# A change to a kernel

A Trainium2 kernel in raw Bass. Each change is traced through the code before it is run; then its result is given, and at the end why.

## The inputs

From the reference program:

~~~python
kernel_name = 'mk_rec_standalone_d1_rec_r8_e3acd2'
_drawn_inputs = setup_inputs
def setup_inputs(seed: int=0):
    np.random.seed(seed)
    _w = jnp.asarray
    def _rec_inputs():
        import jax
        import jax.numpy as jnp
        _rk = jax.random.key(seed)
        r_x0 = -0.000292821 + 1.00034 * jax.random.normal(jax.random.fold_in(_rk, 1), (512, 32, 64), jnp.float32)
        return r_x0
    r_x0 = _rec_inputs()
    def _L0_rec_setup():
        import jax, jax.numpy as jnp
        import numpy as np
        BATCH, FIELD, EMB = (256, 32, 64)
        LAYER_SIZES = [64, 64, 64]
        OUT_DIM = 1
        FINAL_DIM = sum(LAYER_SIZES)
        def _cin_layer(W, b, xk, x0):
            return jnp.einsum('ohm,bhd,bmd->bod', W, xk, x0) + b[None, :, None]
        key = jax.random.key(seed)
        ks = jax.random.split(key, 10)
        inp = {'x0': jax.random.normal(ks[0], (BATCH, FIELD, EMB), dtype=jnp.float32), 'W1': jax.random.normal(ks[1], (LAYER_SIZES[0], FIELD, FIELD), dtype=jnp.float32) * 0.05, 'b1': jax.random.normal(ks[2], (LAYER_SIZES[0],), dtype=jnp.float32) * 0.05, 'W2': jax.random.normal(ks[3], (LAYER_SIZES[1], LAYER_SIZES[0], FIELD), dtype=jnp.float32) * 0.05, 'b2': jax.random.normal(ks[4], (LAYER_SIZES[1],), dtype=jnp.float32) * 0.05, 'W3': jax.random.normal(ks[5], (LAYER_SIZES[2], LAYER_SIZES[1], FIELD), dtype=jnp.float32) * 0.05, 'b3': jax.random.normal(ks[6], (LAYER_SIZES[2],), dtype=jnp.float32) * 0.05, 'W_out': jax.random.normal(ks[7], (FINAL_DIM, OUT_DIM), dtype=jnp.float32) * 0.05, 'b_out': jax.random.normal(ks[8], (OUT_DIM,), dtype=jnp.float32) * 0.05}
        return inp
    _L0_rec_all = _L0_rec_setup()
    _L0_rec_in = {k: v for k, v in _L0_rec_all.items() if k in ('W1', 'b1', 'W2', 'b2', 'W3', 'b3', 'W_out', 'b_out')}
    del _L0_rec_all
    return {'r_x0': r_x0, 'L0_rec_W1': _L0_rec_in['W1'], 'L0_rec_b1': _L0_rec_in['b1'], 'L0_rec_W2': _L0_rec_in['W2'], 'L0_rec_b2': _L0_rec_in['b2'], 'L0_rec_W3': _L0_rec_in['W3'], 'L0_rec_b3': _L0_rec_in['b3'], 'L0_rec_W_out': _L0_rec_in['W_out'], 'L0_rec_b_out': _L0_rec_in['b_out']}
def setup_inputs(seed=0):
    import zlib
    import numpy as np
    out = dict(_drawn_inputs(seed))
    spreads = {}
    factors = {'L0_rec_b2': 6.441}
    for name, (base, spread) in spreads.items():
        noise = np.random.default_rng([zlib.crc32(name.encode()), seed]).standard_normal(out[name].shape)
        drawn = base * np.exp(spread * noise) if base else spread * noise
        out[name] = jnp.asarray(drawn.astype(out[name].dtype))
    for name, factor in factors.items():
        out[name] = (out[name] * factor).astype(out[name].dtype)
    return out
~~~

## The kernel

This version passes the check below. Lines that stand in the diff are not repeated here, as marked.

~~~python
from contextlib import ExitStack
import numpy as np
import concourse.bass as bass
from concourse import mybir
F32 = mybir.dt.float32
F32R = mybir.dt.float32r
ALU = mybir.AluOpType
ACT = mybir.ActivationFunctionType
AX_X = mybir.AxisListType.X
P = 128
FIELDS = 32
UNITS = 64
# ... lines 13 to 34 stand in the diff
    HALVES = COLS // BANK
    GRANULES = BATCH // (QUADS * BJ)
# ... lines 37 to 42 stand in the diff
            return ctx.enter_context(nc.sbuf_tensor(name, shape, dt))
# ... lines 44 to 79 stand in the diff
        beta_pick = sb("beta_pick", [P, QUADS])
        b23 = sb("b23", [P, P])
# ... lines 82 to 91 stand in the diff
        def diagonals(t):
            return t.rearrange("p (m c) -> p c m", c=DIAG)
        w3_in, w2_in, w1_in, consts_in = sem("w3_in"), sem("w2_in"), sem("w1_in"), sem("consts_in")
        cols_in, cols_late_in, rolls_read, low_zero = sem("cols_in"), sem("cols_late_in"), sem("rolls_in"), sem("low_zero")
        v_done, v_copied, g_done, g_copied = sem("v_done"), sem("v_copied"), sem("g_done"), sem("g_copied")
# ... lines 97 to 110 stand in the diff
            sem("beta_ready"), sem("tail_ready"), sem("y_done"), sem("y_ready"), sem("y_out"))
        def over_granules(engine, body):
            body(0, True, False)
# ... lines 114 to 120 stand in the diff
            return x_all[:, bass.ds(G * COLS, COLS)]
        block = ctx.enter_context(nc.Block())
        @block.sync
        def _(sp):
            x_dram = x.rearrange("(G j g) m d -> G (g m) j d", j=BJ, g=QUADS)
            def load_x(G):
                sp.dma_start(x_cols(G).rearrange("p (j d) -> p j d", d=EMB),
# ... lines 128 to 153 stand in the diff
            sp.wait_ge(y_out, 16)
        @block.gpsimd
        def _(pool):
            pool.dma_start(picks[:].rearrange("p a b -> p (a b)"), picks_in).then_inc(cols_late_in, 16)
            pool.dma_start(cols[0:UNITS, 3:4], b2.rearrange("(p o) -> p o", o=1)).then_inc(cols_late_in, 16)
            pool.dma_start(cols[UNITS:P, 3:4], b3.rearrange("(p o) -> p o", o=1)).then_inc(cols_late_in, 16)
            pool.dma_start(cols[:, 4:5], W_out[UNITS:3 * UNITS, :]).then_inc(cols_late_in, 16)
            pool.dma_start(cols[:, 5:6], b_out.rearrange("(p o) -> p o", o=1).to_broadcast((P, 1))).then_inc(cols_late_in, 16)
# ... lines 162 to 172 stand in the diff
                    lows(QUADS * G + g, g % 2, first and g < 2)
            over_granules(pool, granule)
        @block.scalar
        def _(act):
            act.dma_start(w3_col[UNITS:P, :], W_out[2 * UNITS:3 * UNITS, :]).then_inc(cols_in, 16)
            act.dma_start(v_w2[:, FIELDS:FIELDS + 1], W_out[UNITS:2 * UNITS, :]).then_inc(cols_in, 16)
            act.dma_start(w2_sb, W2.rearrange("o h m -> o (h m)")).then_inc(w2_in, 16)
            act.dma_start(rows64(wg)[0:UNITS, :, 0:FIELDS], W1).then_inc(w1_in, 16)
            def x_high(G, first):
                act.wait_ge(x_in, 16 * G + 16)
                if not first:
# ... lines 184 to 218 stand in the diff
                    rows64(wg)[UNITS:P, 16 * part:16 * (part + 1), 0:FIELDS].rearrange("p (a b) c -> p a b c", a=2),
                    g_psum[:, 2 * part:2 * part + 2, :, 0:FIELDS], ACT.Copy).then_inc(g_copied, 1)
                if part == 0:
                    highs(0, 0, AB, True)
            act.wait_ge(g_copied, 2)
            act.wait_ge(w1_in, 16)
            nc.scalar.activation(rows64(wgt)[:, :, FIELDS:FIELDS + FIELDS // 2],
# ... lines 226 to 241 stand in the diff
                        highs(c + 1, (g + 1) % 2, AB, first and g == 0)
# ... lines 243 to 250 stand in the diff
                act.wait_ge(half_done, h + 1)
                nc.scalar.activation(q_sb[0:UNITS, 1, h * BANK:(h + 1) * BANK], acc[UNITS:P, 2 + h, :],
                                     ACT.Identity, bias=cols[UNITS:P, 0:1]).then_inc(q_ready, 1)
        @block.vector
# ... lines 255 to 293 stand in the diff
                    dve.wait_ge(summed, 2 * G + pair_slot)
                nc.vector.scalar_tensor_tensor(
                    out=hq[UNITS * s:UNITS * (s + 1), pair_slot, :],
                    in0=acc[0:UNITS, 2 * s:2 * s + 2, :].rearrange("p a b -> p (a b)"), scalar=cols[0:UNITS, 0:1],
                    in1=q_sb[0:UNITS, s, :], op0=ALU.add, op1=ALU.mult).then_inc(hq_done, 1)
            def sum_hq(G, pair_slot):
                dve.wait_ge(hq_done, QUADS * G + 2 * pair_slot + 2)
                nc.vector.tensor_reduce(hq_sum[:, pair_slot, bass.ds(G * BJ, BJ)],
                                        hq[:, pair_slot, :].rearrange("p (j d) -> p j d", d=EMB),
# ... lines 303 to 311 stand in the diff
            nc.vector.tensor_copy(v_rep[:], acc[0:UNITS, 0, 0:FIELDS].unsqueeze(1).to_broadcast((UNITS, QUADS, FIELDS))
                                  ).then_inc(v_copied, 1)
            monomials(0, 0, 0, AB, True)
            monomials(0, 0, 0, AC, True)
            monomials(0, 0, 0, BC, True)
            dve.wait_ge(g_copied, 2)
            for k in range(2):
                nc.vector.tensor_copy(low[UNITS:P, k, :].rearrange("p (a b) -> p a b", a=G_BANKS),
                                      g_psum[:, :, :, FIELDS]).then_inc(low_done, 1)
            dve.wait_ge(w1_in, 16)
            nc.vector.tensor_copy(rows64(wg)[:, :, FIELDS:FIELDS + FIELDS // 2],
                                  rows64(wg)[:, :, 0:FIELDS // 2]).then_inc(wg_doubled, 1)
            nc.vector.tensor_copy(rows64(wgt)[:, :, 0:FIELDS],
                                  rows64(wg)[:, :, 0:FIELDS].rearrange("p r m -> p m r")).then_inc(wg_doubled, 1)
            dve.wait_ge(wg_doubled, 2)
            dve.wait_ge(wgt_done, 1)
# ... lines 328 to 354 stand in the diff
            nc.vector.tensor_scalar(beta_pick[:], picks[:, 2, :], beta[:, 0:1], None, ALU.mult).then_inc(tail_ready, 1)
            nc.vector.tensor_copy(b23[:], cols[:, 3:4].to_broadcast((P, P))).then_inc(tail_ready, 1)
            nc.vector.tensor_scalar(w23[:], cols[:, 4:5].to_broadcast((P, QUADS)), float(EMB), None, ALU.mult).then_inc(tail_ready, 1)
            def granule(G, first, last):
                for g in range(QUADS):
                    c = QUADS * G + g
# ... lines 361 to 375 stand in the diff
                        else:
                            sum_hq(G - 1, 1)
                    if g == 0 and not last:
                        x_low(G + 1)
                    if g == 1 and not last:
                        sq_low(G + 1)
                    if g == 3:
                        sum_x(G)
            over_granules(dve, granule)
            for h in range(HALVES):
                cut = slice(h * BANK, (h + 1) * BANK)
                dve.wait_ge(q_ready, CHUNKS + h)
                if h == 0:
                    dve.wait_ge(summed, 2 * GRANULES - 1)
                nc.vector.scalar_tensor_tensor(
                    out=hq[UNITS:P, 1, cut], in0=acc[0:UNITS, 2 + h, :], scalar=cols[0:UNITS, 0:1],
                    in1=q_sb[0:UNITS, 1, cut], op0=ALU.add, op1=ALU.mult).then_inc(hq_done, 1)
                dve.wait_ge(hq_done, CHUNKS + h)
                at = (GRANULES - 1) * BJ + h * BJ // HALVES
# ... lines 395 to 401 stand in the diff
            pe.wait_ge(cols_in, 32)
            w3_v = w3_sb.rearrange("p (h m) -> p m h", m=FIELDS)
            w2_v = w2_sb.rearrange("p (h m) -> p m h", m=FIELDS)
            for m in range(FIELDS):
                mm = nc.tensor.matmul(acc[0:UNITS, 0, m:m + 1], w3_v[:, m, :], w3_col[UNITS:P, :], start=True, stop=True)
            mm.then_inc(v_done, 1)
            def g_and_l(fields):
                for m in fields:
                    at = (m % G_FIELDS) * (FIELDS + 1)
                    mm = nc.tensor.matmul(acc[UNITS:P, m // G_FIELDS, at:at + FIELDS + 1], w2_v[:, m, :], v_w2[:],
# ... lines 412 to 470 stand in the diff
                    c, s = QUADS * G + g, g % 2
                    nG, ng = (G, g + 1) if g < QUADS - 1 else (G + 1, 0)
                    def out(h):
                        return acc[:, 2 * s + h, :]
# ... lines 475 to 481 stand in the diff
                        cut = stack[:, g, h * BANK:(h + 1) * BANK]
                        nc.tensor.matmul(out(h), low_hi[:], cut, start=True, stop=False)
                        mm = nc.tensor.matmul(out(h), low_lo[:], cut, start=False, stop=False)
                    mm.then_inc(stack_used, 1)
                    roll(c + 1, nG, ng, C, False)
                    for t in range(TILES):
# ... lines 488 to 513 stand in the diff
            nc.tensor.matmul(out, hq_sum[:, 0, :], picks[:, 0, :], start=False, stop=False)
            pe.wait_ge(summed, 2 * GRANULES + 1)
            nc.tensor.matmul(out, hq_sum[:, 1, :], picks[:, 1, :], start=False, stop=True).then_inc(y_done, 1)
def kernel(r_x0, L0_rec_W1, L0_rec_b1, L0_rec_W2, L0_rec_b2, L0_rec_W3, L0_rec_b3, L0_rec_W_out, L0_rec_b_out):
    import concourse.bacc as bacc
    from concourse.bass_utils import run_bass_kernel_spmd
# ... lines 520 to 526 stand in the diff
    build(nc, *args, y)
    result = run_bass_kernel_spmd(nc, [arrays], core_ids=[0])
    return result.results[0]["y"]
~~~

## The check

Each version is built for the chip and then run in the instruction-level simulator with its race detector on. The run must end, and the outputs must be finite and agree with the reference within bounds. A version can fail by a data race, a semaphore race, a deadlock, NaN or inf, wrong values, a read of memory that it has not written, or a refusal by the build. The simulator fills memory that was never written with NaN and refuses most reads of bytes that still belong to an earlier tile.

## Change 1, to the kernel above

~~~diff
--- before.py
+++ after.py
@@ -13,22 +13,24 @@
 QUADS = P // FIELDS
 ROLLS = ((1, 2, 3, 4), (6, 9, 11, 14), (12, 13, 15, 16))
 B, C, D = range(3)
-AB, AC, BC, AD = range(4)
+AB, AC, DD, BC = range(4)
 TILES = 4
-SPLIT = 3
+PRODUCTS = (AB, AC, BC)
+TURN = {t: n + 1 for n, t in enumerate(PRODUCTS)}
 BANK = 512
 def constants():
-    eye = np.eye(P, dtype=np.float32)
     row, col = np.arange(P)[:, None], np.arange(P)[None, :]
-    rolls = [
-        (row < 2 * FIELDS) & (row % FIELDS == (col % FIELDS + np.array(roll)[col // FIELDS]) % FIELDS)
-        for roll in ROLLS
-    ]
+    own = row % FIELDS == col % FIELDS
+    rolled_c, rolled_d = (row % FIELDS == (col % FIELDS + np.array(ROLLS[i])[col // FIELDS]) % FIELDS for i in (C, D))
+    is_x = row < 2 * FIELDS
+    rolls = np.concatenate([is_x & rolled_c, is_x & (own | rolled_d)], 1)
+    excess = -1.0 * (col >= 2 * FIELDS) * (own | rolled_d.T)
+    turns = np.concatenate([np.eye(P), np.eye(P) / 2, excess], 1)
     g = np.arange(QUADS)[None, :]
     half = row // UNITS
     picks = [(g // 2 == s) & (g % 2 == half) for s in range(2)] + [row // FIELDS == g]
-    return eye, np.concatenate(rolls, 1).astype(np.float32), np.concatenate(picks, 1).astype(np.float32)
-def build(nc, x, W1, b1, W2, b2, W3, b3, W_out, b_out, eye_in, rolls_in, picks_in, y):
+    return turns.astype(np.float32), rolls.astype(np.float32), np.concatenate(picks, 1).astype(np.float32)
+def build(nc, x, W1, b1, W2, b2, W3, b3, W_out, b_out, turns_in, rolls_in, picks_in, y):
     BATCH, _, EMB = x.shape
     BJ = 16
     COLS = BJ * EMB
@@ -37,6 +39,7 @@
     CHUNKS = GRANULES * QUADS
     MM = FIELDS * FIELDS
     HOM = UNITS * FIELDS
+    PAIRS = QUADS // 2
     KINDS = 4
     with ExitStack() as ctx:
         def sb(name, shape, dt=F32):
@@ -44,36 +47,32 @@
         def sem(name):
             return ctx.enter_context(nc.semaphore(name))
         acc = ctx.enter_context(nc.psum_tensor("acc", [P, 4, BANK], F32))
-        rolled = ctx.enter_context(nc.psum_tensor("rolled", [P, 4, BANK], F32))
+        rolled = ctx.enter_context(nc.psum_tensor("rolled", [P, 2, HALVES, BANK], F32))
         x_all = sb("x_all", [P, GRANULES * COLS])
         x_rep = sb("x_rep", [P, QUADS, COLS])
-        parts = sb("parts", [P, KINDS, COLS], F32R)
-        x_sq = sb("x_sq", [P, COLS])
+        b_rep = sb("b_rep", [P, QUADS, COLS])
+        parts = sb("parts", [P, KINDS, COLS])
         stack = sb("stack", [P, QUADS, COLS], F32R)
-        z = sb("z", [P, 2, TILES, COLS])
-        z_hi = sb("z_hi", [P, 2, SPLIT, COLS], F32R)
-        z_lo = sb("z_lo", [P, 2, SPLIT, COLS], F32R)
-        b_sb = sb("b_sb", [P, 2, COLS])
+        z = sb("z", [P, TILES, COLS])
+        z_hi = sb("z_hi", [P, 2, TILES, COLS], F32R)
+        z_lo = sb("z_lo", [P, 2, TILES, COLS], F32R)
         late = sb("late", [P, 4, COLS])
         hq = late[:, 0:2, :]
         q_sb = late[:, 2:4, :]
         hq_sum = sb("hq_sum", [P, 2, GRANULES * BJ])
         x_sum = sb("x_sum", [P, GRANULES * BJ])
-        eye = sb("eye", [P, P])
-        rolls_f = sb("rolls_f", [P, len(ROLLS), P])
-        rolls = sb("rolls", [P, len(ROLLS), P], F32R)
+        turns = sb("turns", [P, 3, P])
+        eye, eye_half, excess = (turns[:, i, :] for i in range(3))
+        rolls = sb("rolls", [P, 2, P], F32R)
         picks = sb("picks", [P, 3, QUADS])
         cols = sb("cols", [P, 8])
         w3_col = sb("w3_col", [P, 1])
         v_w2 = sb("v_w2", [UNITS, FIELDS + 1])
         v_rep = sb("v_rep", [UNITS, QUADS, FIELDS])
-        sym = sb("sym", [P, TILES, QUADS, FIELDS])
-        BC0, BC1 = ROLLS[C][0] - ROLLS[B][0], ROLLS[C][3] - ROLLS[B][3]
-        sym_bc = sb("sym_bc", [P, BC1 - BC0 + 1, 2 * FIELDS])
         low = sb("low", [P, KINDS, FIELDS])
-        w_hi = sb("w_hi", [P, SPLIT, P], F32R)
-        w_lo = sb("w_lo", [P, SPLIT, P], F32R)
-        w_full = sb("w_full", [P, TILES - SPLIT, P]) if SPLIT < TILES else None
+        w_hi = sb("w_hi", [P, TILES, P], F32R)
+        w_lo = sb("w_lo", [P, TILES, P], F32R)
+        w_dd = sb("w_dd", [P, P])
         low_hi = sb("low_hi", [P, P], F32R)
         low_lo = sb("low_lo", [P, P], F32R)
         beta = sb("beta", [P, 1])
@@ -82,10 +81,15 @@
         w23 = sb("w23", [P, QUADS])
         y_sb = sb("y_sb", [P, QUADS])
         DIAG = 2 * FIELDS + 1
-        setup = z[:, 1, :, :].rearrange("p a b -> p (a b)")
+        setup = x_all[:, 3 * COLS:]
         wg = setup[:, 0:FIELDS * DIAG]
         w2_sb = setup[0:UNITS, 2 * MM:4 * MM]
         w3_sb = setup[UNITS:P, 2 * MM:4 * MM]
+        sym = setup[:, 4 * MM:4 * MM + TILES * P].rearrange("p (t k m) -> p t k m", k=QUADS, m=FIELDS)
+        BC0, BC1 = ROLLS[C][0] - ROLLS[B][0], ROLLS[C][3] - ROLLS[B][3]
+        sym_bc = setup[:, 4 * MM + TILES * P:4 * MM + TILES * P + (BC1 - BC0 + 1) * 2 * FIELDS].rearrange(
+            "p (k m) -> p k m", m=2 * FIELDS)
+        rolls_f = parts[:, 3, 0:2 * P]
         wgt = late[:].rearrange("p a b -> p (a b)")[:, 0:FIELDS * DIAG]
         def rows64(t):
             return t[:, 0:2 * MM].rearrange("p (m c) -> p m c", c=2 * FIELDS)
@@ -97,14 +101,18 @@
         wg_doubled, wgt_done, sym_done, low_done = (
             sem("wg_doubled"), sem("wgt_done"), sem("sym_done"), sem("low_done"))
         table_in, half_done = sem("table_in"), sem("half_done")
-        turned, hi_done, weights_ready, rolls_ready = sem("turned"), sem("hi_done"), sem("weights_ready"), sem("rolls_ready")
+        dd_turned, dd_copied, turned, low_turned = sem("dd_turned"), sem("dd_copied"), sem("turned"), sem("low_turned")
+        hi_done, weights_ready, rolls_ready = sem("hi_done"), sem("weights_ready"), sem("rolls_ready")
         x_in = sem("x_in")
         x_hi_done, x_lo_done = sem("x_hi_done"), sem("x_lo_done")
         sq_done, sq_hi_done, sq_lo_done = sem("sq_done"), sem("sq_hi_done"), sem("sq_lo_done")
         stack_in = [sem(f"stack_in{g}") for g in range(QUADS)]
-        rep_in = [sem(f"rep_in{g}") for g in range(QUADS)]
-        roll_done, b_copied, z_done, hi_ready, lo_ready, z_used = (
-            sem("roll_done"), sem("b_copied"), sem("z_done"), sem("hi_ready"), sem("lo_ready"), sem("z_used"))
+        first_in = [sem(f"first_in{p}") for p in range(PAIRS)]
+        rep_in = [sem(f"rep_in{p}") for p in range(PAIRS)]
+        b_in = [sem(f"b_in{p}") for p in range(PAIRS)]
+        c_rolled, d_rolled, squared, z_done = sem("c_rolled"), sem("d_rolled"), sem("squared"), sem("z_done")
+        hi_ready, lo_ready, square_lo_ready, z_used = (
+            sem("hi_ready"), sem("lo_ready"), sem("square_lo_ready"), sem("z_used"))
         stack_used, q_ready, hq_done, summed, x_summed = (
             sem("stack_used"), sem("q_ready"), sem("hq_done"), sem("summed"), sem("x_summed"))
         beta_ready, tail_ready, y_done, y_ready, y_out = (
@@ -114,7 +122,6 @@
             with engine.Fori(1, GRANULES - 1) as G:
                 body(G, False, False)
             body(GRANULES - 1, False, True)
-        B_SLOT, C_SLOT, D_SLOT = (0, 2), (2, 0), (0, 2)
         G_BANKS, G_FIELDS = 4, FIELDS // 4
         g_psum = acc[UNITS:P, :, 0:G_FIELDS * (FIELDS + 1)].rearrange("p a (b c) -> p a b c", c=FIELDS + 1)
         def x_cols(G):
@@ -128,26 +135,62 @@
                              x_dram[bass.ds(G, 1)].rearrange("o p j d -> (o p) j d")).then_inc(x_in, 16)
             sp.dma_start(w3_sb, W3.rearrange("o h m -> o (h m)")).then_inc(w3_in, 16)
             load_x(0)
-            sp.dma_start(eye[:], eye_in).then_inc(consts_in, 16)
-            sp.dma_start(rolls_f[:].rearrange("p t c -> p (t c)"), rolls_in).then_inc(rolls_read, 16)
+            sp.dma_start(rolls_f, rolls_in).then_inc(rolls_read, 16)
+            sp.dma_start(turns[:].rearrange("p t c -> p (t c)"), turns_in).then_inc(consts_in, 16)
+            def first_quadrant(G, p, first):
+                if not first:
+                    sp.wait_ge(z_done, len(PRODUCTS) * (QUADS * (G - 1) + 2 * p + 1) + TURN[AC])
+                    sp.nop(nofuse=True)
+                for g in (2 * p, 2 * p + 1):
+                    sp.dma_start(x_rep[0:FIELDS, g, :],
+                                 x_all[FIELDS * g:FIELDS * (g + 1), bass.ds(G * COLS, COLS)]).then_inc(first_in[p], 16)
+            def other_quadrants(G, p):
+                sp.wait_ge(first_in[p], 32 * (G + 1))
+                sp.nop(nofuse=True)
+                pair = slice(2 * p, 2 * p + 2)
+                for k in range(1, QUADS):
+                    sp.dma_start(x_rep[FIELDS * k:FIELDS * (k + 1), pair, :], x_rep[0:FIELDS, pair, :]).then_inc(rep_in[p], 16)
+            def b_tiles(G, p, first):
+                if not first:
+                    sp.wait_ge(z_done, len(PRODUCTS) * (QUADS * (G - 1) + 2 * p + 2))
+                    sp.nop(nofuse=True)
+                sp.wait_ge(rep_in[p], 16 * (QUADS - 1) * (G + 1))
+                sp.nop(nofuse=True)
+                pair = slice(2 * p, 2 * p + 2)
+                for k, roll in enumerate(ROLLS[B]):
+                    sp.dma_start(b_rep[FIELDS * k:FIELDS * (k + 1), pair, :],
+                                 x_rep[roll:roll + FIELDS, pair, :]).then_inc(b_in[p], 16)
+            def stack_kinds(G, g, first):
+                if not first:
+                    sp.wait_ge(stack_used, QUADS * (G - 1) + g + 1)
+                    sp.nop(nofuse=True)
+                for k, ready in enumerate((x_hi_done, x_lo_done, sq_hi_done, sq_lo_done)):
+                    if g == 0:
+                        sp.wait_ge(ready, G + 1)
+                        sp.nop(nofuse=True)
+                    sp.dma_start(stack[FIELDS * k:FIELDS * (k + 1), g, :].bitcast(F32),
+                                 parts[FIELDS * g:FIELDS * (g + 1), k, :]).then_inc(stack_in[g], 16)
             def granule(G, first, last):
-                sp.wait_ge(x_in, 16 * G + 16)
-                for g in range(QUADS):
-                    if not first:
-                        sp.wait_ge(z_done, TILES * (QUADS * (G - 1) + g + 1))
-                    for k in range(QUADS):
-                        sp.dma_start(x_rep[FIELDS * k:FIELDS * (k + 1), g, :],
-                                     x_all[FIELDS * g:FIELDS * (g + 1), bass.ds(G * COLS, COLS)]).then_inc(rep_in[g], 16)
-                    if not first:
-                        sp.wait_ge(stack_used, QUADS * (G - 1) + g + 1)
-                        sp.nop(nofuse=True)
-                    for k, ready in enumerate((x_hi_done, x_lo_done, sq_hi_done, sq_lo_done)):
-                        if g == 0:
-                            sp.wait_ge(ready, G + 1)
-                        sp.dma_start(stack[FIELDS * k:FIELDS * (k + 1), g, :].bitcast(F32),
-                                     parts[FIELDS * g:FIELDS * (g + 1), k, :].bitcast(F32)).then_inc(stack_in[g], 16)
-                    if g == 0 and not last:
-                        load_x(G + 1)
+                if first:
+                    sp.wait_ge(x_in, 16)
+                    first_quadrant(G, 0, first)
+                    stack_kinds(G, 0, first)
+                other_quadrants(G, 0)
+                b_tiles(G, 0, first)
+                if not first:
+                    stack_kinds(G, 0, first)
+                if not last:
+                    load_x(G + 1)
+                stack_kinds(G, 1, first)
+                first_quadrant(G, 1, first)
+                stack_kinds(G, 2, first)
+                other_quadrants(G, 1)
+                stack_kinds(G, 3, first)
+                b_tiles(G, 1, first)
+                if not last:
+                    sp.wait_ge(x_in, 16 * (G + 2))
+                    sp.nop(nofuse=True)
+                    first_quadrant(G + 1, 0, False)
             over_granules(sp, granule)
             sp.wait_ge(y_ready, 1)
             sp.dma_start(y.rearrange("(p g) o -> p (g o)", g=QUADS), y_sb[:]).then_inc(y_out, 16)
@@ -162,11 +205,11 @@
             pool.dma_start(cols[0:UNITS, 0:1], b1.rearrange("(p o) -> p o", o=1)).then_inc(cols_late_in, 16)
             pool.dma_start(cols[UNITS:P, 0:1], W_out[0:UNITS, :]).then_inc(cols_late_in, 16)
             def lows(c, s, first):
-                for t in range(SPLIT):
-                    pool.wait_ge(hi_ready, SPLIT * c + t + 1)
+                for t in PRODUCTS:
+                    pool.wait_ge(hi_ready, TILES * c + t + 1)
                     if not first:
                         pool.wait_ge(z_used, TILES * (c - 2) + t + 1)
-                    nc.gpsimd.tensor_tensor(z_lo[:, s, t, :], z[:, s, t, :], z_hi[:, s, t, :].bitcast(F32),
+                    nc.gpsimd.tensor_tensor(z_lo[:, s, t, :], z[:, t, :], z_hi[:, s, t, :].bitcast(F32),
                                             ALU.subtract).then_inc(lo_ready, 1)
             def granule(G, first, last):
                 for g in range(QUADS):
@@ -184,35 +227,35 @@
                     for g in range(QUADS):
                         act.wait_ge(stack_in[g], 16 * KINDS * G)
                 act.nop(nofuse=True)
-                nc.scalar.activation(parts[:, 0, :], x_cols(G), ACT.Copy).then_inc(x_hi_done, 1)
-            def square(G, first):
-                if not first:
-                    act.wait_ge(sq_lo_done, G)
-                act.nop(nofuse=True)
-                nc.scalar.activation(x_sq[:], x_cols(G), ACT.Square).then_inc(sq_done, 1)
+                nc.scalar.activation(parts[:, 0, :].bitcast(F32R), x_cols(G), ACT.Copy).then_inc(x_hi_done, 1)
+            def square(G):
+                nc.scalar.activation(parts[:, 2, :].bitcast(F32R), x_cols(G), ACT.Square).then_inc(sq_hi_done, 1)
+                nc.scalar.activation(parts[:, 3, :], x_cols(G), ACT.Square).then_inc(sq_done, 1)
             def highs(c, s, t, first):
-                act.wait_ge(z_done, TILES * c + t + 1)
+                act.wait_ge(z_done, len(PRODUCTS) * c + TURN[t])
                 if not first:
                     act.wait_ge(z_used, TILES * (c - 2) + t + 1)
-                nc.scalar.activation(z_hi[:, s, t, :], z[:, s, t, :], ACT.Copy).then_inc(hi_ready, 1)
+                nc.scalar.activation(z_hi[:, s, t, :], z[:, t, :], ACT.Copy).then_inc(hi_ready, 1)
+            def squares(c, s, first):
+                act.wait_ge(d_rolled, c + 1)
+                if not first:
+                    act.wait_ge(z_used, TILES * (c - 2) + DD + 1)
+                d = rolled[:, 1, :, :].rearrange("p a b -> p (a b)")
+                nc.scalar.activation(z_hi[:, s, DD, :], d, ACT.Square).then_inc(hi_ready, 1)
+                if s or not first:
+                    act.wait_ge(square_lo_ready, c)
+                nc.scalar.activation(z[:, DD, :], d, ACT.Square).then_inc(squared, 1)
             def q_out(c, s, first):
                 act.wait_ge(z_used, TILES * (c + 1))
                 if not first:
                     act.wait_ge(hq_done, c - 1)
                 nc.scalar.activation(q_sb[0:UNITS, s, :], acc[UNITS:P, 2 * s:2 * s + 2, :].rearrange("p a b -> p (a b)"),
                                      ACT.Identity, bias=cols[UNITS:P, 0:1]).then_inc(q_ready, 1)
-            def copy_b(c, s, first):
-                act.wait_ge(roll_done, len(ROLLS) * c + B + 1)
-                if not first:
-                    act.wait_ge(z_done, TILES * (c - 2) + BC + 1)
-                src = B_SLOT[s]
-                nc.scalar.activation(b_sb[:, s, :], rolled[:, src:src + 2, :].rearrange("p a b -> p (a b)"),
-                                     ACT.Copy).then_inc(b_copied, 1)
             act.wait_ge(low_zero, 1)
             nc.scalar.activation(low[0:UNITS, 2:4, :], low[0:UNITS, 0:2, :], ACT.Square).then_inc(table_in, 1)
             x_high(0, True)
-            square(0, True)
-            copy_b(0, 0, True)
+            act.wait_ge(rolls_ready, 1)
+            square(0)
             for part in range(2):
                 act.wait_ge(g_done, part + 1)
                 nc.scalar.activation(
@@ -226,16 +269,16 @@
                                  rows64(wg)[:, 0:FIELDS // 2, 0:FIELDS].rearrange("p r m -> p m r"),
                                  ACT.Copy).then_inc(wgt_done, 1)
             highs(0, 0, AC, True)
+            squares(0, 0, True)
             highs(0, 0, BC, True)
-            act.wait_ge(turned, 2)
-            nc.scalar.activation(w_hi[:].rearrange("p t c -> p (t c)"), acc[:, 0, 0:SPLIT * P], ACT.Copy).then_inc(hi_done, 1)
+            act.wait_ge(turned, 1)
+            nc.scalar.activation(w_hi[:].rearrange("p t c -> p (t c)"), acc[:, 0, :], ACT.Copy).then_inc(hi_done, 1)
+            act.wait_ge(low_turned, 1)
             nc.scalar.activation(low_hi[:], acc[:, 1, 0:P], ACT.Copy).then_inc(hi_done, 1)
             act.wait_ge(cols_late_in, 7 * 16)
             def granule(G, first, last):
                 for g in range(QUADS):
                     c = QUADS * G + g
-                    if not (last and g == QUADS - 1):
-                        copy_b(c + 1, (g + 1) % 2, first and g == 0)
                     if not (first and g == 0):
                         q_out(c - 1, (g + 1) % 2, first and g < 3)
                     if not (last and g == QUADS - 1):
@@ -243,8 +286,9 @@
                         if g == 0 and not last:
                             x_high(G + 1, False)
                         highs(c + 1, (g + 1) % 2, AC, first and g == 0)
+                        squares(c + 1, (g + 1) % 2, first and g == 0)
                         if g == 0 and not last:
-                            square(G + 1, False)
+                            square(G + 1)
                         highs(c + 1, (g + 1) % 2, BC, first and g == 0)
             over_granules(act, granule)
             for h in range(HALVES):
@@ -255,39 +299,33 @@
         def _(dve):
             def x_low(G):
                 dve.wait_ge(x_hi_done, G + 1)
-                nc.vector.tensor_tensor(parts[:, 1, :], x_cols(G), parts[:, 0, :].bitcast(F32),
+                nc.vector.tensor_tensor(parts[:, 1, :].bitcast(F32R), x_cols(G), parts[:, 0, :],
                                         ALU.subtract).then_inc(x_lo_done, 1)
-            def sq_high(G):
+            def sq_low(G):
                 dve.wait_ge(sq_done, G + 1)
-                nc.vector.tensor_copy(parts[:, 2, :], x_sq[:]).then_inc(sq_hi_done, 1)
-            def sq_low(G):
-                dve.wait_ge(sq_hi_done, G + 1)
-                nc.vector.tensor_tensor(parts[:, 3, :], x_sq[:], parts[:, 2, :].bitcast(F32),
+                nc.vector.tensor_tensor(parts[:, 3, :].bitcast(F32R), parts[:, 3, :], parts[:, 2, :],
                                         ALU.subtract).then_inc(sq_lo_done, 1)
             def sum_x(G):
                 dve.wait_ge(x_in, 16 * G + 16)
                 nc.vector.tensor_reduce(x_sum[:, bass.ds(G * BJ, BJ)], x_cols(G).rearrange("p (j d) -> p j d", d=EMB),
                                         AX_X, ALU.add).then_inc(x_summed, 1)
             def monomials(c, G, g, t, first):
-                if t == 0:
-                    dve.wait_ge(rep_in[g], 16 * QUADS * (G + 1))
                 if t == AB:
-                    dve.wait_ge(b_copied, c + 1)
+                    dve.wait_ge(rep_in[g // 2], 16 * (QUADS - 1) * (G + 1))
+                    dve.wait_ge(b_in[g // 2], 16 * QUADS * (G + 1))
                 if t == AC:
-                    dve.wait_ge(roll_done, len(ROLLS) * c + C + 1)
-                if t == AD:
-                    dve.wait_ge(roll_done, len(ROLLS) * c + D + 1)
-                if not first:
-                    if t < SPLIT:
-                        dve.wait_ge(lo_ready, SPLIT * (c - 2) + t + 1)
-                    else:
-                        dve.wait_ge(z_used, TILES * (c - 2) + t + 1)
-                s = g % 2
-                slot = (C_SLOT if t in (AC, BC) else D_SLOT)[s]
-                from_psum = rolled[:, slot:slot + 2, :].rearrange("p a b -> p (a b)")
-                one = b_sb[:, s, :] if t == AB else from_psum
-                other = b_sb[:, s, :] if t == BC else x_rep[:, g, :]
-                nc.vector.tensor_tensor(z[:, s, t, :], one, other, ALU.mult).then_inc(z_done, 1)
+                    dve.wait_ge(c_rolled, c + 1)
+                if not first:
+                    dve.wait_ge(lo_ready, len(PRODUCTS) * (c - 1) + TURN[t])
+                a, b = x_rep[:, g, :], b_rep[:, g, :]
+                one, other = (a, b) if t == AB else (rolled[:, 0, :, :].rearrange("p a b -> p (a b)"), a if t == AC else b)
+                nc.vector.tensor_tensor(z[:, t, :], one, other, ALU.mult).then_inc(z_done, 1)
+            def square_low(c, s, first):
+                dve.wait_ge(squared, c + 1)
+                if not first:
+                    dve.wait_ge(z_used, TILES * (c - 2) + DD + 1)
+                nc.vector.tensor_tensor(z_lo[:, s, DD, :], z[:, DD, :], z_hi[:, s, DD, :].bitcast(F32),
+                                        ALU.subtract).then_inc(square_lo_ready, 1)
             def h_times_q(c, s, G, pair_slot, first):
                 dve.wait_ge(q_ready, c + 1)
                 if not (first and pair_slot == 0):
@@ -303,9 +341,8 @@
                                         AX_X, ALU.add).then_inc(summed, 1)
             nc.vector.memset(low[0:UNITS, 0:2, :], 0.0).then_inc(low_zero, 1)
             dve.wait_ge(rolls_read, 16)
-            nc.vector.tensor_copy(rolls[:], rolls_f[:]).then_inc(rolls_ready, 1)
+            nc.vector.tensor_copy(rolls[:].rearrange("p t c -> p (t c)"), rolls_f).then_inc(rolls_ready, 1)
             x_low(0)
-            sq_high(0)
             sq_low(0)
             dve.wait_ge(v_done, 1)
             nc.vector.tensor_copy(v_w2[:, 0:FIELDS], acc[0:UNITS, 0, 0:FIELDS]).then_inc(v_copied, 1)
@@ -328,27 +365,28 @@
             w_k, wt_k = diagonals(wg), diagonals(wgt)
             def both_orders(to, pick):
                 nc.vector.tensor_tensor(to, pick(w_k), pick(wt_k), ALU.add).then_inc(sym_done, 1)
-            both_orders(sym[:, AB, :, :], lambda w: w[:, 1:5, :])
+            both_orders(sym[:, DD, 0:2, :], lambda w: w[:, 12:14, :])
+            both_orders(sym[:, DD, 2:3, :], lambda w: w[:, 15:16, :])
+            nc.vector.tensor_copy(sym[:, DD, 3:4, :], w_k[:, 16:17, :]).then_inc(sym_done, 1)
+            dve.wait_ge(table_in, 1)
+            nc.vector.tensor_copy(low[:, 2:4, :], w_k[:, 0:1, :].to_broadcast((P, 2, FIELDS))).then_inc(low_done, 1)
             for side in range(2):
                 both_orders(sym_bc[:, :, FIELDS * side:FIELDS * (side + 1)], lambda w: w[:, BC0:BC1 + 1, :])
+            both_orders(sym[:, AB, :, :], lambda w: w[:, 1:5, :])
             both_orders(sym[:, AC, :, :].rearrange("p (a k) m -> p a k m", a=2),
                         lambda w: w[:, 6:16, :].rearrange("p (a k) m -> p a k m", a=2)[:, :, 0:4:3, :])
-            both_orders(sym[:, AD, 0:2, :], lambda w: w[:, 12:14, :])
-            both_orders(sym[:, AD, 2:3, :], lambda w: w[:, 15:16, :])
-            nc.vector.tensor_copy(sym[:, AD, 3:4, :], w_k[:, 16:17, :]).then_inc(sym_done, 1)
-            dve.wait_ge(table_in, 1)
-            nc.vector.tensor_copy(low[:, 2:4, :], w_k[:, 0:1, :].to_broadcast((P, 2, FIELDS))).then_inc(low_done, 1)
-            dve.wait_ge(sym_done, 3)
+            dve.wait_ge(dd_turned, 1)
+            nc.vector.tensor_copy(w_dd[:], acc[:, 2, 0:P]).then_inc(dd_copied, 1)
+            dve.wait_ge(sym_done, 3 + 2)
             for j in range(QUADS):
                 b = ROLLS[B][j]
                 nc.vector.tensor_copy(sym[:, BC, j, :], sym_bc[:, ROLLS[C][j] - b - BC0, b:b + FIELDS]).then_inc(sym_done, 1)
-            monomials(0, 0, 0, AD, True)
+            square_low(0, 0, True)
+            dve.wait_ge(hi_done, 1)
+            nc.vector.tensor_tensor(w_lo[:].rearrange("p t c -> p (t c)"), acc[:, 0, :],
+                                    w_hi[:].bitcast(F32).rearrange("p t c -> p (t c)"), ALU.subtract).then_inc(weights_ready, 1)
             dve.wait_ge(hi_done, 2)
-            nc.vector.tensor_tensor(w_lo[:].rearrange("p t c -> p (t c)"), acc[:, 0, 0:SPLIT * P],
-                                    w_hi[:].bitcast(F32).rearrange("p t c -> p (t c)"), ALU.subtract).then_inc(weights_ready, 1)
             nc.vector.tensor_tensor(low_lo[:], acc[:, 1, 0:P], low_hi[:].bitcast(F32), ALU.subtract).then_inc(weights_ready, 1)
-            if SPLIT < TILES:
-                nc.vector.tensor_copy(w_full[:].rearrange("p t c -> p (t c)"), acc[:, 0, SPLIT * P:]).then_inc(weights_ready, 1)
             nc.vector.tensor_copy(beta[:], acc[:, 1, 2 * P:2 * P + 1]).then_inc(beta_ready, 1)
             dve.wait_ge(beta_ready, 1)
             dve.wait_ge(cols_late_in, 7 * 16)
@@ -361,15 +399,13 @@
                     nG, ng = (G, g + 1) if g < QUADS - 1 else (G + 1, 0)
                     more = not (last and g == QUADS - 1)
                     if more:
-                        monomials(c + 1, nG, ng, AB, first and g == 0)
-                        monomials(c + 1, nG, ng, AC, first and g == 0)
-                    if g == 1 and not last:
-                        sq_high(G + 1)
+                        monomials(c + 1, nG, ng, AB, False)
+                        monomials(c + 1, nG, ng, AC, False)
                     if not (first and g == 0):
                         h_times_q(c - 1, (g + 1) % 2, G if g else G - 1, ((g + 3) % 4) // 2, first)
                     if more:
-                        monomials(c + 1, nG, ng, BC, first and g == 0)
-                        monomials(c + 1, nG, ng, AD, first and g == 0)
+                        monomials(c + 1, nG, ng, BC, False)
+                        square_low(c + 1, (g + 1) % 2, first and g == 0)
                     if g % 2 == 0 and not (first and g == 0):
                         if g == 2:
                             sum_hq(G, 0)
@@ -395,7 +431,7 @@
                 nc.vector.tensor_reduce(hq_sum[:, 1, at:at + BJ // HALVES], hq[:, 1, cut].rearrange("p (j d) -> p j d", d=EMB),
                                         AX_X, ALU.add).then_inc(summed, 1)
             dve.wait_ge(y_done, 1)
-            nc.vector.tensor_scalar(y_sb[:], rolled[:, 2, 0:QUADS], cols[:, 5:6], None, ALU.add).then_inc(y_ready, 1)
+            nc.vector.tensor_scalar(y_sb[:], rolled[:, 1, 0, 0:QUADS], cols[:, 5:6], None, ALU.add).then_inc(y_ready, 1)
         @block.tensor
         def _(pe):
             pe.wait_ge(w3_in, 16)
@@ -412,59 +448,63 @@
                                           start=True, stop=True)
                 return mm
             def roll(c, G, g, i, first):
-                if i == B:
+                if i == C:
                     pe.wait_ge(stack_in[g], 16 * KINDS * (G + 1))
-                    if not first:
-                        pe.wait_ge(z_done, TILES * (c - 1) + BC + 1)
-                if i == C and not first:
-                    pe.wait_ge(z_done, TILES * (c - 1) + AD + 1)
-                if i == D:
-                    pe.wait_ge(b_copied, c + 1)
-                slot = (B_SLOT, C_SLOT, D_SLOT)[i][g % 2]
+                if not first:
+                    if i == C:
+                        pe.wait_ge(z_done, len(PRODUCTS) * c)
+                    else:
+                        pe.wait_ge(squared, c)
                 for h in range(HALVES):
-                    mm = nc.tensor.matmul(rolled[:, slot + h, :], rolls[:, i, :],
+                    mm = nc.tensor.matmul(rolled[:, i - C, h, :], rolls[:, i - C, :],
                                           stack[:, g, h * BANK:(h + 1) * BANK], start=True, stop=True)
-                mm.then_inc(roll_done, 1)
+                mm.then_inc(c_rolled if i == C else d_rolled, 1)
             pe.wait_ge(w2_in, 16)
             pe.wait_ge(v_copied, 2)
-            g_and_l(range(0, 8))
+            g_and_l(range(0, 16)).then_inc(g_done, 1)
             pe.wait_ge(rolls_ready, 1)
-            roll(0, 0, 0, B, True)
-            g_and_l(range(8, 16)).then_inc(g_done, 1)
             roll(0, 0, 0, C, True)
             g_and_l(range(16, 32)).then_inc(g_done, 1)
             roll(0, 0, 0, D, True)
             pe.wait_ge(consts_in, 16)
-            pe.wait_ge(low_zero, 1)
-            pe.wait_ge(low_done, 3)
-            nc.tensor.transpose(acc[:, 1, 0:P], low[:].rearrange("p k m -> p (k m)"), eye[:]).then_inc(turned, 1)
             pe.wait_ge(cols_late_in, 7 * 16)
             nc.tensor.matmul(acc[:, 1, 2 * P:2 * P + 1], v_rep[:].rearrange("p g m -> p (g m)"), cols[0:UNITS, 3:4],
                              start=True, stop=True)
+            def turn(to, t):
+                return nc.tensor.matmul(to, sym[:, t, :, :].rearrange("p k m -> p (k m)"), eye_half if t == DD else eye,
+                                        start=True, stop=True)
+            pe.wait_ge(sym_done, 3)
+            turn(acc[:, 2, 0:P], DD).then_inc(dd_turned, 1)
+            pe.wait_ge(low_zero, 1)
+            pe.wait_ge(low_done, 3)
+            nc.tensor.matmul(acc[:, 1, 0:P], low[:].rearrange("p k m -> p (k m)"), eye, start=True, stop=False)
+            pe.wait_ge(dd_copied, 1)
+            nc.tensor.matmul(acc[:, 1, 0:P], excess, w_dd[:], start=False, stop=True).then_inc(low_turned, 1)
             pe.wait_ge(sym_done, 7 + QUADS)
             for t in range(TILES):
-                mm = nc.tensor.transpose(acc[:, 0, t * P:(t + 1) * P], sym[:, t, :, :].rearrange("p k m -> p (k m)"), eye[:])
+                mm = turn(acc[:, 0, t * P:(t + 1) * P], t)
             mm.then_inc(turned, 1)
-            pe.wait_ge(weights_ready, 2 + (SPLIT < TILES))
+            pe.wait_ge(weights_ready, 2)
             pe.wait_ge(beta_ready, 1)
+            def lo_wait(c, t):
+                if t == DD:
+                    pe.wait_ge(square_lo_ready, c + 1)
+                else:
+                    pe.wait_ge(lo_ready, len(PRODUCTS) * c + TURN[t])
             def by_halves(c, g, s, out):
                 pe.wait_ge(hq_done, c - 1)
                 for h in range(HALVES):
                     cut = slice(h * BANK, (h + 1) * BANK)
                     nc.tensor.matmul(out(h), low_hi[:], stack[:, g, cut], start=True, stop=False)
                     nc.tensor.matmul(out(h), low_lo[:], stack[:, g, cut], start=False, stop=False)
-                    for t in range(SPLIT):
+                    for t in range(TILES):
                         if h == 0:
-                            pe.wait_ge(hi_ready, SPLIT * c + t + 1)
+                            pe.wait_ge(hi_ready, TILES * c + t + 1)
                         nc.tensor.matmul(out(h), w_hi[:, t, :], z_hi[:, s, t, cut], start=False, stop=False)
                         nc.tensor.matmul(out(h), w_lo[:, t, :], z_hi[:, s, t, cut], start=False, stop=False)
                         if h == 0:
-                            pe.wait_ge(lo_ready, SPLIT * c + t + 1)
+                            lo_wait(c, t)
                         mm = nc.tensor.matmul(out(h), w_hi[:, t, :], z_lo[:, s, t, cut], start=False, stop=t == TILES - 1)
-                    for t in range(SPLIT, TILES):
-                        if h == 0:
-                            pe.wait_ge(z_done, TILES * c + t + 1)
-                        mm = nc.tensor.matmul(out(h), w_full[:, t - SPLIT, :], z[:, s, t, cut], start=False, stop=t == TILES - 1)
                     mm.then_inc(half_done, 1)
             def granule(G, first, last):
                 for g in range(QUADS):
@@ -475,7 +515,6 @@
                     if last and g == QUADS - 1:
                         by_halves(c, g, s, out)
                         continue
-                    roll(c + 1, nG, ng, B, False)
                     if not (first and g < 2):
                         pe.wait_ge(hq_done, c - 1)
                     for h in range(HALVES):
@@ -488,26 +527,20 @@
                         if t == AC:
                             roll(c + 1, nG, ng, D, False)
                         end = t == TILES - 1
-                        if t < SPLIT:
-                            pe.wait_ge(hi_ready, SPLIT * c + t + 1)
-                            for h in range(HALVES):
-                                cut = z_hi[:, s, t, h * BANK:(h + 1) * BANK]
-                                nc.tensor.matmul(out(h), w_hi[:, t, :], cut, start=False, stop=False)
-                                nc.tensor.matmul(out(h), w_lo[:, t, :], cut, start=False, stop=False)
-                            pe.wait_ge(lo_ready, SPLIT * c + t + 1)
-                            for h in range(HALVES):
-                                mm = nc.tensor.matmul(out(h), w_hi[:, t, :], z_lo[:, s, t, h * BANK:(h + 1) * BANK],
-                                                      start=False, stop=end)
-                        else:
-                            pe.wait_ge(z_done, TILES * c + t + 1)
-                            for h in range(HALVES):
-                                mm = nc.tensor.matmul(out(h), w_full[:, t - SPLIT, :], z[:, s, t, h * BANK:(h + 1) * BANK],
-                                                      start=False, stop=end)
+                        pe.wait_ge(hi_ready, TILES * c + t + 1)
+                        for h in range(HALVES):
+                            cut = z_hi[:, s, t, h * BANK:(h + 1) * BANK]
+                            nc.tensor.matmul(out(h), w_hi[:, t, :], cut, start=False, stop=False)
+                            nc.tensor.matmul(out(h), w_lo[:, t, :], cut, start=False, stop=False)
+                        lo_wait(c, t)
+                        for h in range(HALVES):
+                            mm = nc.tensor.matmul(out(h), w_hi[:, t, :], z_lo[:, s, t, h * BANK:(h + 1) * BANK],
+                                                  start=False, stop=end)
                         mm.then_inc(z_used, 1)
             over_granules(pe, granule)
             pe.wait_ge(tail_ready, 3)
             pe.wait_ge(x_summed, GRANULES)
-            out = rolled[:, 2, 0:QUADS]
+            out = rolled[:, 1, 0, 0:QUADS]
             nc.tensor.matmul(out, b23[:], w23[:], start=True, stop=False)
             nc.tensor.matmul(out, x_sum[:], beta_pick[:], start=False, stop=False)
             pe.wait_ge(summed, 2 * GRANULES - 1)
@@ -520,7 +553,7 @@
     names = ["x", "W1", "b1", "W2", "b2", "W3", "b3", "W_out", "b_out"]
     given = [r_x0, L0_rec_W1, L0_rec_b1, L0_rec_W2, L0_rec_b2, L0_rec_W3, L0_rec_b3, L0_rec_W_out, L0_rec_b_out]
     arrays = {n: np.ascontiguousarray(a) for n, a in zip(names, given)}
-    arrays["eye_in"], arrays["rolls_in"], arrays["picks_in"] = constants()
+    arrays["turns_in"], arrays["rolls_in"], arrays["picks_in"] = constants()
     nc = bacc.Bacc("TRN2", target_bir_lowering=False, num_devices=1)
     args = [nc.dram_tensor(n, a.shape, mybir.dt.from_np(a.dtype), kind="ExternalInput").ap() for n, a in arrays.items()]
     y = nc.dram_tensor("y", (arrays["x"].shape[0], 1), F32, kind="ExternalOutput").ap()
~~~

### Trace

1. The hunks, in order.
 - Constants: `AB, AC, DD, BC = range(4)`, `PRODUCTS`, `TURN`, and `turns` (eye, eye/2, excess). The D roll matrix now holds `own | rolled_d`.
 - Buffers: `rolled` becomes [P,2,HALVES,BANK]. `b_rep` is new, `z` has one slot, and `z_hi`/`z_lo` hold four tiles. `setup`, `sym` and `sym_bc` move into `x_all`; `rolls_f` moves into `parts[:,3]`; `w_dd` is new.
 - Semaphores: `first_in`, `rep_in`, `b_in` per pair; `c_rolled`, `d_rolled`, `squared`, `square_lo_ready`, `dd_turned`, `dd_copied`, `low_turned`.
 - SP: replication in pairs through `x_rep`, with `b_tiles` shifted from it.
 - Pool: `lows` over `PRODUCTS`.
 - ACT: `square` writes parts 2 and 3, `squares` is new, `copy_b` is gone.
 - DVE: `monomials` with three products, `square_low`, and a new setup order.
 - PE: new rolls, and a reordered setup for beta, low and turns.
 - Tail: `out` moves to `rolled[:,1,0,0:QUADS]`; the array is named `turns_in`.

2. Algebra of DD. The D roll gives s = x_m + x_{m+r}, since rows 0-31 are x high and 32-63 x low. Its square is x_m² + x_{m+r}² + 2·x_m·x_{m+r}. The weight is sym/2 through `eye_half`, so the cross term gets sym, and the two squares must lose sym/2. `excess[r,i]` is -1 for i ≥ 64 where i%32 equals m (`own`) or (m+r)%32 (`rolled_d.T`). The matmul `excess`, `w_dd` therefore subtracts sym/2 from both the high and low square rows. For roll 16 one order only is taken by `w_k[:, 16:17, :]`, as each pair occurs twice. The values agree.

3. Does the setup fit in `x_all`, and is it dead in time? GRANULES = 512/64 = 8, so columns 3072..8191 give 5120. wg takes 0..2079, W2/W3 2048..4095 once wg's 2080 is set beside them, sym 4096..4607, and sym_bc (BC0 = 5, BC1 = 10) 6·64 = 384 up to 4992.
 wg's last 32 columns overlap W2/W3, exactly as in the old carving, where `wg_doubled` follows the PE's use. `load_x(3)` is issued in granule 2 after `b_tiles(2,0)` has waited `z_done` ≥ 18. That count lies behind the DVE setup, which waited `hi_done`, which waited `turned`. The region is dead by then.

4. `rolls_f` in parts 3: `rolls_in` DMA, DVE copy to `rolls`, `rolls_ready`, then ACT `act.wait_ge(rolls_ready, 1)` before `square(0)`. Ordered. For G+1, `x_high` waits `stack_in[g]` ≥ 64(G+1) for every g before `square` overwrites parts 2 and 3. That covers the DMA reads and `sq_low`, on whose increment those DMAs waited.

5. SP counts. `first_in[p]` gains 32 per granule, `rep_in[p]` 48, `b_in[p]` 64; the waits are 32(G+1), 48(G+1), 64(G+1). `b_tiles` reads rows roll..roll+31, at most 4..35, written by the k = 1 copy. Reuse of `x_rep` pair 0 for G = 1 waits `z_done` ≥ 3·1+2 = 5, which is chunk 1's AC, the last reader on DVE. Reuse of `b_rep` waits 6, chunk 1's BC. For G = 7, pair 1: 3·(24+3)+2 = 83 = chunk 27 AC. These close.

6. Main loop. `hi_ready` rises in the ACT order AB, AC, DD, BC, matching 4c+t+1. `lo_ready` is 3c+TURN. `monomials` for c = 1 waits `lo_ready` ≥ 1, 2, 3, by which time Pool has read chunk 0's z, and Pool waited on ACT's read. `squares` for c = 1 has s = 1 and waits `square_lo_ready` ≥ 1. Roll C of c+1 waits `z_done` ≥ 3(c+1), roll D waits `squared` ≥ c+1; both producers lie one iteration back. A middle trip, c = 10: DVE's chunk 11 AC needs `c_rolled` 12, which PE issues in chunk 10 after `hq_done` ≥ 9. `h_times_q` of chunk 8 gave that in the preceding iteration. No cycle appears.

7. PE setup. In the old order `pe.wait_ge(low_done, 3)` stood before every write into acc after G. The new order is:
 `roll(0, 0, 0, D, True)`, `pe.wait_ge(consts_in, 16)`, `pe.wait_ge(cols_late_in, 7 * 16)`, then
 `nc.tensor.matmul(acc[:, 1, 2 * P:2 * P + 1], v_rep...)`, and only later `pe.wait_ge(low_done, 3)`.
 What lives in acc bank 1 at that point? `g_psum = acc[UNITS:P, :, 0:G_FIELDS * (FIELDS + 1)]`, with G_FIELDS = 8, so columns 0..263 of each bank on partitions 64..127. For m = 15 the G matmul writes bank 1, at = 7·33 = 231, columns 231..263. The beta matmul has a 128-column `v_rep`, so it writes all 128 partitions at column 256. That is G for field 15, entry 25, on partitions 64..127.

8. Who reads that entry? ACT, part 0: `g_psum[:, 2 * part:2 * part + 2, :, 0:FIELDS]` covers banks 0 and 1, entries 0..31, so entry 25 of field 15 is among them. ACT starts on `g_done` ≥ 1. DVE then reads `g_psum[:, :, :, FIELDS]` in bank 1 too, after `g_copied` ≥ 2.

9. Does any PE wait before the beta matmul follow the ACT read? `w2_in`, `v_copied`, `rolls_ready`: earlier than G. `stack_in[0]` ≥ 64: needs x and square parts, which ACT makes before its part loop. First rolls carry no `z_done` or `squared` wait. `consts_in` is one early SP load. `cols_late_in` = 112 comes from the seven printed Pool loads, which carry no wait among the printed lines. None depends on `g_copied` or `low_done`. So PE's write and ACT's read of the same PSUM bytes are unordered, and so is PE's write against DVE's bank 1 read. The Trainium skill's page on PSUM says two engines on one bank and quadrant must be kept apart by a semaphore, since the hardware does not arbitrate. The race exists on every schedule in which a detector looks for ordering; in time, ACT often reads first, but nothing forces it.

10. Remaining places. The DD turn into bank 2 waits `sym_done` ≥ 3, after DVE's low copies and `g_copied`, so it is ordered. The low matmul waits `low_done`; its start in bank 1 clears bits but not the beta data. Turns into bank 0 wait `sym_done` ≥ 11: DD 3, sym_bc 2, AB 1, AC 1, BC 4, total 11. `sym_done` ≥ 5 covers sym_bc. The tail's `out` in `rolled[:,1,0]` follows the last `squares` through the last chunk's `hi_ready`. These hold.

11. Weighing: the algebra, counts and loop order hold. The one fault is the beta matmul moved ahead of `low_done`, overwriting column 256 of bank 1 while ACT may still read G there. It lies in straight-line setup, before any loop trip. The forecast is a report of unordered PE write against ACT or DVE read in PSUM; wrong values would come only later.

Verdict before the run: it fails with a data race (chance of passing: 5 in 100).

### Result

The version failed with a data race.

~~~text
PsumBankConflict: PSUM bank conflict (core 0): PE WRITE(acc) and the earlier Activation READ(acc) both use PSUM bank 1, partitions 64-95, and nothing orders them: the earlier instruction is Activation instruction #9 and engine PE is only synchronized with Activation instructions through #8.
Prior Instruction I-516 : ACT Activation wait:S[g_done]>=1 out=[dt.float32@x_all_set+527360:[[8192, 64], [64, 16], [1, 32]]] in=[dt.float32@acc_set+131072:[[2048, 64], [512, 2], [33, 8], [1, 32]], 0, 1, 0] func=ActivationFunctionType.Copy  update:S[g_copied]++1
Current Instruction I-1304 :  PE Matmult wait:S[cols_late_in]>=112 out=[dt.float32@acc_set+768:[[2048, 128], [1, 1]]] in=[dt.float32@cols_set+3:[[8, 64], [1, 1]], dt.float32@v_rep_set:[[128, 64], [1, 128]]] start_tensor_calc=True stop_tensor_calc=True tile_size=(64, 128) tile_position=(0, 0) 
~~~

## Trying a fix

Steps 7 to 9 already found this fault. I-1304, with output at `acc_set+768`, is the beta matmul at column 256 of bank 1; I-516, Activation #9, is the part 0 G copy. The matmul has to follow `low_done` 3, which lies behind `g_copied` 2 and the DVE reads.

~~~diff
--- before.py
+++ after.py
@@ -469,6 +469,4 @@
             pe.wait_ge(consts_in, 16)
             pe.wait_ge(cols_late_in, 7 * 16)
-            nc.tensor.matmul(acc[:, 1, 2 * P:2 * P + 1], v_rep[:].rearrange("p g m -> p (g m)"), cols[0:UNITS, 3:4],
-                             start=True, stop=True)
             def turn(to, t):
                 return nc.tensor.matmul(to, sym[:, t, :, :].rearrange("p k m -> p (k m)"), eye_half if t == DD else eye,
@@ -478,4 +476,6 @@
             pe.wait_ge(low_zero, 1)
             pe.wait_ge(low_done, 3)
+            nc.tensor.matmul(acc[:, 1, 2 * P:2 * P + 1], v_rep[:].rearrange("p g m -> p (g m)"), cols[0:UNITS, 3:4],
+                             start=True, stop=True)
             nc.tensor.matmul(acc[:, 1, 0:P], low[:].rearrange("p k m -> p (k m)"), eye, start=True, stop=False)
             pe.wait_ge(dd_copied, 1)
~~~

The third `low_done` needs `g_copied` 2 and both G column copies, so every read of G precedes the moved write. No count changes, and `low_done` does not depend on beta or the DD turn. The matmul stays ahead of the low and `excess` pair, whose accumulation bits its `start=True` would otherwise clear, and ahead of `low_turned`. The main risk is a second fault in the rewritten loop that this setup race hid; its counts close on a recount. Chance of passing: 80 in 100.

The patched version passed the check.

The run confirms that the moved matmul is ordered after every read of G, and it reports no second fault behind the race; the patched version was not run on a chip. The patch cures the fault and keeps the rest of the change. It gives up only the early start of the beta matmul, which now also waits for the third `low_done`. The early `cols_late_in` wait stays, so the DD turn still waits for those loads. The sentence that the matmul "has to follow `low_done` 3" is stricter than needed: the reads of G end with the second `low_done`, since the copy that gives the third reads no PSUM.

## Why change 1 failed

The deciding rule is that PE and ACT need an order between them on one PSUM bank and quadrant. The Trainium skill's page on PSUM says that the hardware does not arbitrate, so a chip is exposed; an early beta would also replace entry 25 of G's field 15. Before the change, `pe.wait_ge(low_done, 3)` stood ahead of beta, and DVE's first two `low_done` copies follow `dve.wait_ge(g_copied, 2)`.

The trace in hindsight. The forecast was right, and steps 7 to 9 decided it. Step 9 is false in one detail: "needs x and square parts, which ACT makes before its part loop". DVE makes the two low parts, in `x_low` and `sq_low`; they also precede G, so the conclusion stands. Step 5 is loose where it says that the rows `b_tiles` reads are "written by the k = 1 copy": that copy writes only rows 32 to 35 of them, and the rows up to 31 come from `first_quadrant`, on whose `first_in` the copies waited, so the order holds. The recounts 18, 5, 6, 83 and 11 agree. Step 9's "ACT often reads first" is a guess about timing, not run. The pass of the patched version supports steps 2 to 6 and 10 in the simulator only. The DVE read named beside ACT's is not in the message; the patched version orders it through `low_done`.

To carry over. When a PE write is moved ahead of a wait during setup, list the older data still in that PSUM bank and quadrant, and check that a remaining wait follows the last ScalarE or VectorE read of it, even if the write is one column wide.
